# A change to a kernel

A Trainium2 kernel in raw Bass. Each change is traced through the code before it is run; then its result is given, and at the end why.

## The inputs

From the reference program:

~~~python
kernel_name = 'mk_adj_resnorm_d2_adj_256_1ca573'
~~~

The reference program's inputs, by name, type and shape:

~~~text
x: float32 [8, 2048, 256]
adj: float32 [8, 2048, 2048]
L0_gnn_weight: float32 [256, 256]
L0_gnn_bias: float32 [256]
L1_gnn_epsilon: float32 []
L1_gnn_W1: float32 [256, 1024]
L1_gnn_b1: float32 [1024]
L1_gnn_rms_weight: float32 [1024]
L1_gnn_W2: float32 [1024, 256]
L1_gnn_b2: float32 [256]
~~~

## The kernel

This version passes the check below. Parts that the changes do not touch are left out, as marked.

~~~python
from contextlib import ExitStack
import concourse.bass as bass
from concourse import mybir
F32 = mybir.dt.float32
F32R = mybir.dt.float32r
ALU = mybir.AluOpType
ACT = mybir.ActivationFunctionType
P = 128
QUADS = 4
QP = P // QUADS
LN_EPS = 1e-5
DEG_EPS = 1e-5
RMS_EPS = 1e-6
FILL = 2
def build(nc, x, adj, w0, bias0, eps, w1, b1, rms_w, w2, b2, y):
    B, N, D = x.shape
    H = w1.shape[1]
    NT = N // P
    CH = 512
    NJ = N // CH
    TPC = CH // P
    DK = D // P
    HK = H // P
    QW = N // QUADS
    UT = 2
    UPC = NT // UT
    UNITS = 2 * NJ * UPC
    RING = 3
    assert D == 256 and QW == CH and UPC == 8 and TPC == QUADS and DK == 2
# ... lines 30 to 34 left out
    agg_scratch = nc.dram_tensor("agg_scratch", [B * NJ, P, DK * CH], F32)
    x1_scratch = nc.dram_tensor("x1_scratch", [B * NJ, P, TPC * D], F32)
    with ExitStack() as both:
        def keep(name, shape, dt=F32):
            return both.enter_context(nc.sbuf_tensor(name, shape, dt))
        def keep_sem(name):
            return both.enter_context(nc.semaphore(name))
# ... lines 42 to 46 left out
        w1s = in_at("w1s", [P, 2, DK, H], 0, F32R)
        w2s = in_at("w2s", [P, HK, 2, D], 2, F32R)
        agg_raw = in_at("agg_raw", [P, 2, DK, CH], 4)
        agg_in = in_at("agg_in", [P, 2, 2, DK, CH], 14, F32R)
        x1_offset = nc.sbuf_base
        x1 = keep("x1", [P, 2 * TPC, D])
# ... lines 53 to 55 left out
        agg = keep("agg", [P, 2, DK, CH], F32R)
        agg_rows = nc.alloc_sbuf_tensor_at("agg_rows", [P, QUADS, CH], F32, offset=agg_offset)
# ... lines 58 to 62 left out
        psum = [both.enter_context(nc.psum_tensor(f"bank{i}", [P, CH], F32)) for i in range(8)]
        shared = locals()
        aggregate(nc, shared)
        dense(nc, shared)
POOL_UNITS = ((1, 3, 5, 7), (1, 3), (3,), (2, 5), (3, 7), (2, 6), (2, 6), (1, 3, 6))
DVE_SUMS = (13,)
PART_TILES = 8
LATE_TILES = 2
FOLD_AT = (7, 2)
DEG_AT = (7, 5)
PART_AT = {(5, 2): [0], (5, 4): [1], (5, 6): [2], (6, 0): [3], (6, 2): [4], (6, 4): [5], (6, 6): [6], (7, 0): [7]}
NODE_LOAD_AT = {(1, 4): [8], (1, 7): [9], (2, 3): [10], (2, 6): [11], (3, 2): [12], (3, 5): [13], (4, 1): [14], (4, 4): [15]}
NODE_SUM_AT = {(1, 7): [8], (2, 3): [9], (2, 6): [10], (3, 2): [11], (3, 5): [12], (4, 1): [13], (4, 4): [14], (4, 7): [15]}
T_AT = {(5, 2): [0], (5, 4): [1], (5, 6): [2], (6, 0): [3], (6, 2): [4], (6, 4): [5], (6, 6): [6], (7, 0): [7],
        (7, 2): [8], (7, 5): [9], (8, 0): [10], (8, 2): [11], (8, 4): [12], (8, 7): [13]}
LATE_T_AT = {(1, 1): [14], (1, 4): [15]}
# ... lines 79 to 88 stand in the diff
X1_FEAT_AT = {(3, 3): [0], (3, 4): [1], (3, 5): [2], (3, 6): [3], (4, 2): [4], (4, 3): [5], (4, 6): [6], (4, 7): [7]}
def aggregate(nc, g):
    B, N, D, NT, CH, NJ, TPC, DK, UT, UPC, UNITS, RING = (
        g[k] for k in ("B", "N", "D", "NT", "CH", "NJ", "TPC", "DK", "UT", "UPC", "UNITS", "RING"))
    adj_rows, adj_nodes, x_rows, x_pairs, agg_scratch, x1_scratch = (
        g[k] for k in ("adj_rows", "adj_nodes", "x_rows", "x_pairs", "agg_scratch", "x1_scratch"))
    ident, psum, at, w1s, w2s, x1, x1_rows, sum_rows, agg_raw, agg, agg_rows = (
        g[k] for k in ("ident", "psum", "at", "w1s", "w2s", "x1", "x1_rows", "sum_rows", "agg_raw", "agg", "agg_rows"))
    b1_sb, rms_sb, agg_stored, agg_here, w_ready = (
        g[k] for k in ("b1_sb", "rms_sb", "agg_stored", "agg_here", "w_ready"))
    last_batch = B - 1
    CPB = 2 * NJ
    LU = NJ * UPC
    XS = 4
    X1S = 2 * TPC
    PAIRS = NT // UT
    with ExitStack() as ctx:
        def sb(name, shape, dt=F32):
            return ctx.enter_context(nc.sbuf_tensor(name, shape, dt))
        def sem(name):
            return ctx.enter_context(nc.semaphore(name))
        feat_offset = nc.sbuf_base
        feat = sb("feat", [P, NT, 2, D], F32R)
        unit_hi = sb("unit_hi", [P, RING, UT * CH], F32R)
        unit_lo = sb("unit_lo", [P, RING, UT * CH], F32R)
        w0s = sb("w0s", [P, DK, 2, D], F32R)
        fold = sb("fold", [P, P])
        bias = sb("bias", [P, D])
        eps_sb = sb("eps_sb", [P, 1])
        third = sb("third", [P, QUADS, CH])
        x_in = third[:, 0:2, :].rearrange("p q (s d) -> p (q s) d", d=D)
        part = sb("part", [P, NT, QUADS])
        sums = sb("sums", [P, NT])
        deg = sb("deg", [P, NT])
        dinv = sb("dinv", [P, NT])
        minus_half = sb("minus_half", [P, NT])
        wait_here = sb("wait_here", [P, 1])
        ln_eps = sb("ln_eps", [P, TPC])
        stats = sb("stats", [P, 6])
        mean_var = sb("mean_var", [P, TPC, 2])
        var_eps = sb("var_eps", [P, TPC])
        rstd = sb("rstd", [P, TPC])
        w0_in = sum_rows[:, 0:DK * D].rearrange("p (k d) -> p k d", d=D)
# ... lines 132 to 138 stand in the diff
                                             offset=feat_offset + i * QUADS * CH * 4)[:, :, :] for i in range(4)]
        feat_x = nc.alloc_sbuf_tensor_at("feat_x", [P, NT, 2, D], F32, offset=feat_offset)
        places = [third[:, :, :], x1_rows[:, :, :], agg_rows[:, :, :], *feat_rows,
                  sum_rows[:, :].rearrange("p (q f) -> p q f", q=QUADS)]
# ... lines 143 to 149 stand in the diff
        sum_rows_in = sem("sum_rows_in")
        x_loaded = [sem(f"x_loaded{s}") for s in range(XS)]
        x_pair_in = [sem(f"x_pair_in{p}") for p in range(PAIRS)]
        consts_in = sem("consts_in")
        pool_consts = sem("pool_consts")
        w0_hi = sem("w0_hi")
        w0_ready = sem("w0_ready")
        act_summed = sem("act_summed")
        dve_summed = sem("dve_summed")
        node_summed = sem("node_summed")
        transposed = sem("transposed")
        sums_folded = sem("sums_folded")
        deg_ready = sem("deg_ready")
        dinv_ready = sem("dinv_ready")
# ... lines 164 to 166 left out
        unit_free = sem("unit_free")
# ... lines 168 to 170 left out
        agg_lo = sem("agg_lo")
        w_in = sem("w_in")
        w_hi = sem("w_hi")
        y_ready = sem("y_ready")
        biased = sem("biased")
        summed = sem("summed")
        stats_done = sem("stats_done")
        var_ready = sem("var_ready")
        veps_ready = sem("veps_ready")
        rstd_ready = sem("rstd_ready")
        x1_ready = sem("x1_ready")
        x1_stored = [sem(f"x1_stored{h}") for h in range(2)]
        eps_added = sem("eps_added")
        block = ctx.enter_context(nc.Block())
        def over_batches(eng, body):
# ... lines 186 to 192 stand in the diff
            c, u = unit_of(b, slot_c, slot_u)
            j = c % NJ
            return at[:, UT * u:UT * u + UT, j * CH:(j + 1) * CH]
        def ring_view(ring, b, c, u):
            return ring[:, (b * UNITS + c * UPC + u) % RING, :].rearrange("p (t n) -> p t n", t=UT)
        def pool_splits(c, u):
            return u in POOL_UNITS[c]
        def pool_units(n):
            return sum(pool_splits(v // UPC, v % UPC) for v in range(n))
        POOL_TOTAL = pool_units(UNITS)
        def wait_lo(eng, b, n):
            p = pool_units(n)
            if n - p:
                eng.wait_ge(dve_lo, b * (UNITS - POOL_TOTAL) + n - p)
            if p:
                eng.wait_ge(pool_lo, b * POOL_TOTAL + p)
# ... lines 209 to 218 left out
            assert s == place_of(k, True) and k == max(n for n in range(NT) if FIRST_PLACES[n] == s)
            assert k == max(n for n in range(NT) if LATER_PLACES[n] == s)
            return rows_in[s], (FIRST_PLACES.count(s) + b * LATER_PLACES.count(s)) * 16 * QUADS
        def x_here(b, t):
            return x_loaded[t % XS], (b * (NT // XS) + t // XS + 1) * 16 * QUADS
        def rows_view(k, first):
            return places[place_of(k, first)]
        ACT_TILES = NT - len(DVE_SUMS)
        def first_sums(k):
            d = sum(n <= k for n in DVE_SUMS)
            if k in DVE_SUMS:
                return dve_summed, d
            return act_summed, k + 1 - d
# ... lines 232 to 239 stand in the diff
                return [u - 5]
            if c == 2 and u == 0:
                return [TPC - 1]
# ... lines 243 to 249 stand in the diff
                return [u - 4]
            if 2 <= c < NJ and 3 <= u < 7:
# ... lines 252 to 267 stand in the diff
                return [NJ - 1]
            return []
        @block.sync
        def _(sp):
            sp.dma_start(w0_in, g["w0"].rearrange("(k p) d -> p k d", p=P)).then_inc(consts_in, 16)
            sp.dma_start(bias[:, :], g["bias0"].to_broadcast([P, D])).then_inc(consts_in, 16)
            sp.dma_start(eps_sb[:, :], g["eps"].to_broadcast([P, 1])).then_inc(consts_in, 16)
            with nc.allow_non_contiguous_dma(reason="a hidden unit's bias and weight go to its partition"):
                sp.dma_start(b1_sb[:, :], g["b1"].rearrange("(h p) -> p h", p=P)).then_inc(consts_in, 16)
                sp.dma_start(rms_sb[:, :], g["rms_w"].rearrange("(h p) -> p h", p=P)).then_inc(consts_in, 16)
            def wait_all(*waits):
                for semaphore, value in waits:
                    sp.wait_ge(semaphore, value)
# ... lines 281 to 286 left out
            def load_first(k):
                before = max((n for n in range(k) if place_of(n, True) == place_of(k, True)), default=None)
                if place_of(k, True) == SUM_PLACE and before is None:
                    load_rows(0, k, True, (w0_ready, 1))
                elif before is None:
# ... lines 292 to 294 left out
            def load_later(b, k):
                s = place_of(k, False)
                before = max((n for n in range(k) if place_of(n, False) == s), default=None)
                if before is not None and before < PART_TILES:
                    load_rows(b + 1, k, False, (transposed, (b + 1) * NT + before + 1), later_sums(b + 1, before))
                elif before is not None:
# ... lines 301 to 322 left out
            def load_x(b, t):
                src = [x_rows[b, t, q] for q in range(QUADS)]
                if t < XS:
# ... lines 326 to 328 left out
                else:
                    wait_all((summed, b * NT + t - XS + 2))
                for q in range(QUADS):
                    sp.dma_start(x_in[QP * q:QP * (q + 1), t % XS, :], src[q]).then_inc(x_loaded[t % XS], 16)
# ... lines 333 to 345 left out
            def body(b, is_last):
                for c in range(1, CPB + 1):
                    for u in range(UPC):
                        if (c, u) == (1, 0):
                            for t in range(XS):
                                load_x(b, t)
                        for t in (NODE_LOAD_AT if b else FIRST_NODE_LOAD_AT).get((c, u), []) if not is_last else []:
                            load_nodes(b, t)
                        for t in scaled_at(b, c, u):
                            if t + XS < NT:
                                load_x(b, t + XS)
# ... lines 357 to 360 left out
                        for k in ROWS_AT.get((c, u), []):
                            load_later(b, k)
                        for p in X_PAIR_AT.get((c, u), []):
                            load_x_pair(b + 1, p, (unit_free, b * UNITS + (CPB - 1) * UPC + p + 1 + RING))
                if is_last:
                    load_for_dense()
            def load_for_dense():
# ... lines 368 to 373 left out
                wait_lo(sp, last_batch, LU + (NJ - 1) * UPC + 3)
# ... lines 375 to 383 left out
        def _(act):
# ... lines 385 to 396 left out
            def sum_part(b, k):
                act.wait_ge(*rows_here(b + 1, k, False))
                act.wait_ge(act_summed, ACT_TILES + b * PART_TILES + k)
                for q in range(QUADS):
                    last = act.activation(y_ps[q][:, :], rows_view(k, False)[:, q, :], ACT.Copy,
# ... lines 402 to 407 left out
            def split_x(b, t):
# ... lines 409 to 412 left out
                act.wait_ge(x_pair_in[t // UT], (b + 1) * 16 * QUADS)
                act.activation(feat[:, t, 0, :], feat_x[:, t, 1, :], ACT.Copy,
                               scale=dinv[:, t:t + 1]).then_inc(feat_hi, 1)
            def split_x1(b, t):
                act.wait_ge(unit_free, b * UNITS + LU - UPC + t // UT + 1 + RING)
                act.wait_ge(x1_ready, b * NT + t + 1)
                act.copy(feat[:, t, 0, :], x1[:, t % X1S, :]).then_inc(feat_hi, 1)
            def split_unit(b, c, u):
                chunk, part_of = unit_of(b, c, u)
                if chunk < NJ and part_of == 0:
                    act.wait_ge(transposed, b * NT + TPC * (chunk + 1))
                if c >= NJ and u == 0:
                    act.wait_ge(eps_added, b * NJ + c - NJ + 1)
# ... lines 426 to 432 stand in the diff
                        act.wait_ge(agg_stored[p], (b * (NJ // 2) + 1) * 16)
                elif c <= NJ:
                    act.wait_ge(y_ready, b * NT + TPC * c)
                elif c > NJ + 1:
# ... lines 437 to 445 stand in the diff
                act.dma_start(agg_scratch[b * NJ + (c - NJ)],
                              agg_rows[:, DK * (c % 2):DK * (c % 2 + 1), :].rearrange("p k n -> p (k n)"))\
                    .then_inc(agg_stored[c % 2], 16)
            for stored in agg_stored:
                act.sem_inc(stored, 16)
            act.wait_ge(consts_in, 5 * 16)
            act.copy(w0s[:, :, 0, :], w0_in).then_inc(w0_hi, 1)
            def sum_tiles(*tiles):
                for k in tiles:
                    sum_first(k)
            def split_group(g):
                for t in range(TPC * g, TPC * (g + 1)):
                    split_x(0, t)
            def slots(*numbers):
                for n in numbers:
                    split_unit(0, n // UPC, n % UPC)
            sum_tiles(0, 1, 2, 3)
            split_group(0)
            slots(0, 1)
            sum_tiles(4, 5, 6, 7)
            split_group(1)
            slots(2, 3)
            sum_tiles(8)
            slots(4)
            sum_tiles(9)
            slots(5)
            sum_tiles(10)
            slots(6)
            sum_tiles(11)
            slots(7)
# ... lines 476 to 486 stand in the diff
                        split_x(b, t)
                split_unit(b, c % CPB, u)
            def body(b, is_last):
                for c in range(1, CPB):
# ... lines 491 to 498 stand in the diff
                            for t in range(UT * p, UT * (p + 1)):
                                split_x1(b, t)
                        split_unit(b, c, u)
                        if not is_last:
                            for p in X_FEAT_AT.get((c, u), []):
                                for t in range(UT * p, UT * (p + 1)):
                                    split_x(b + 1, t)
                            for k in PART_AT.get((c, u), []):
                                sum_part(b, k)
                            for t in (NODE_SUM_AT if b else FIRST_NODE_SUM_AT).get((c, u), []):
                                sum_nodes(b, t)
                        elif c == CPB - 1 and u == 2:
                            act.wait_ge(w_in, 2 * 16)
                            wait_lo(act, b, LU + (NJ - 1) * UPC + 2)
                            act.copy(w1s[:, 0, :, :], w1_in).then_inc(w_hi, 1)
                            act.copy(w2s[:, :, 0, :], w2_in).then_inc(w_hi, 1)
                if is_last:
                    split_agg(b, CPB - 1)
                    store_agg(b, CPB - 1)
                    return
                for u in range(UPC):
                    if u == 2:
                        split_agg(b, CPB - 1)
                    if u == 3:
                        store_agg(b, CPB - 1)
                    unit(b + 1, CPB, u)
            over_batches(act, body)
        @block.gpsimd
        def _(pool):
# ... lines 528 to 540 left out
            def split_unit(b, c, u):
                pool.wait_ge(hi_ready, b * UNITS + c * UPC + u + 1)
                pool.tensor_tensor(ring_view(unit_lo, b, c, u), at_unit(b, c, u),
                                   ring_view(unit_hi, b, c, u).bitcast(F32), ALU.subtract).then_inc(pool_lo, 1)
            def invert(b):
                pool.wait_ge(deg_ready, b + NJ + 1)
                pool.tensor_tensor(dinv[:, :], deg[:, :], minus_half[:, :], ALU.pow).then_inc(dinv_ready, 1)
            def add_bias(b, t):
                pool.wait_ge(*x_here(b, t))
                pool.tensor_tensor(x_in[:, t % XS, :], x_in[:, t % XS, :], bias[:, :], ALU.add).then_inc(biased, 1)
            def find_rstd(b, j):
                pool.wait_ge(var_ready, b * NJ + j + 1)
                pool.tensor_tensor(var_eps[:, :], mean_var[:, :, 1], ln_eps[:, :], ALU.add).then_inc(veps_ready, 1)
                pool.wait_ge(veps_ready, b * NJ + j + 1)
                pool.tensor_tensor(rstd[:, :], var_eps[:, :], minus_half[:, 0:TPC], ALU.pow).then_inc(rstd_ready, 1)
            def invert_group(g):
                tiles = slice(TPC * g, TPC * (g + 1))
                pool.wait_ge(deg_ready, g + 1)
                pool.tensor_tensor(dinv[:, tiles], deg[:, tiles], minus_half[:, tiles], ALU.pow).then_inc(dinv_ready, 1)
            def slots(first, end):
                for n in range(first, end):
                    if pool_splits(n // UPC, n % UPC):
                        split_unit(0, n // UPC, n % UPC)
            invert_group(0)
            slots(0, 2)
# ... lines 566 to 573 stand in the diff
                        if (c, u) == DEG_AT and not is_last:
                            invert(b)
                        for j in normalised_at(b, c, u):
# ... lines 577 to 583 stand in the diff
                        split_unit(b + 1, 0, u)
            over_batches(pool, body)
        @block.vector
        def _(dve):
            dve.sem_inc(summed, 1)
            dve.sem_inc(agg_lo, 2)
            def transpose_rows(b, k, first):
                if k < NT - LATE_TILES:
                    dve.wait_ge(*rows_here(b, k, first))
                else:
                    dve.wait_ge(*late_rows_here(b, k))
                if b == 0 and k >= NT - LATE_TILES:
                    dve.wait_ge(act_summed, ACT_TILES)
                src = rows_view(k, first).rearrange("p q (t c) -> p q t c", c=QP)
# ... lines 598 to 605 left out
            def split_x(b, t):
                dve.wait_ge(feat_hi, b * 2 * NT + t + 1)
                dve.scalar_tensor_tensor(feat[:, t, 1, :], feat_x[:, t, 1, :], dinv[:, t:t + 1],
# ... lines 609 to 614 left out
            def split_unit(b, c, u):
                if pool_splits(c, u):
                    return
                dve.wait_ge(hi_ready, b * UNITS + c * UPC + u + 1)
                dve.tensor_tensor(ring_view(unit_lo, b, c, u), at_unit(b, c, u),
                                  ring_view(unit_hi, b, c, u).bitcast(F32), ALU.subtract).then_inc(dve_lo, 1)
            def find_group(g):
                dve.wait_ge(sums_folded, g + 1)
                tiles = slice(TPC * g, TPC * (g + 1))
                folded = fold_ps[:, TPC * g * QUADS:TPC * (g + 1) * QUADS].rearrange("p (t q) -> p t q", q=QUADS)
                for q in range(QUADS):
                    rows = slice(q * QP, (q + 1) * QP)
                    last = dve.tensor_scalar(deg[rows, tiles], folded[rows, :, q], DEG_EPS, None, op0=ALU.add)
                last.then_inc(deg_ready, 1)
            def find_deg(b, tiles):
                dve.wait_ge(sums_folded, b + NJ)
                folded = fold_ps[:, 0:tiles * QUADS].rearrange("p (t q) -> p t q", q=QUADS)
                for q in range(QUADS):
                    rows = slice(q * QP, (q + 1) * QP)
                    last = dve.tensor_scalar(deg[rows, 0:tiles], folded[rows, :, q], DEG_EPS, None, op0=ALU.add)
                if tiles < NT:
                    dve.wait_ge(node_summed, b * NODE_TILES)
                    last = dve.tensor_scalar(deg[:, tiles:NT], sums[:, tiles:NT], DEG_EPS, None, op0=ALU.add)
                last.then_inc(deg_ready, 1)
            def split_agg(b, c):
                if c >= NJ:
# ... lines 641 to 647 stand in the diff
            dve.tensor_tensor(w0s[:, :, 1, :], w0_in, w0s[:, :, 0, :].bitcast(F32), ALU.subtract)\
                .then_inc(w0_ready, 1)
            def transpose_tiles(*tiles):
                for k in tiles:
                    sum_first(k)
                    transpose_rows(0, k, True)
            def split_group(g):
                for t in range(TPC * g, TPC * (g + 1)):
                    split_x(0, t)
            def slots(*numbers):
                for n in numbers:
                    split_unit(0, n // UPC, n % UPC)
            transpose_tiles(0, 1, 2, 3)
            find_group(0)
            split_group(0)
            slots(0, 1)
            transpose_tiles(4, 5, 6, 7)
            find_group(1)
            split_group(1)
            slots(2, 3)
            transpose_tiles(8)
            slots(4)
            transpose_tiles(9)
            slots(5)
            transpose_tiles(10)
            slots(6)
            transpose_tiles(11)
            slots(7)
            find_group(2)
# ... lines 677 to 687 stand in the diff
                        split_x(b, t)
                split_unit(b, c % CPB, u)
            def body(b, is_last):
                def add_up(t):
                    if t == X1S or t == X1S + TPC:
                        h = (t - X1S) // TPC
                        dve.wait_ge(x1_stored[h], (b * (NJ // 2) + 1) * 16)
                    if t == 0:
                        dve.wait_ge(transposed, (b + 1) * NT)
                    if t >= X1S:
                        dve.wait_ge(feat_lo, b * 2 * NT + NT + t - X1S + 1)
# ... lines 699 to 705 stand in the diff
                    dve.wait_ge(stats_done, b * NT + t + 1)
                    dve.memset(wait_here[:, :], 0.0)
                    last = dve.bn_aggr(mean_var[:, t % TPC, :], stats[:, :])
                    if t % TPC == TPC - 1:
                        last.then_inc(var_ready, 1)
                def normalise(j):
                    dve.wait_ge(rstd_ready, b * NJ + j + 1)
                    for i in range(TPC):
                        t = TPC * j + i
# ... lines 715 to 721 stand in the diff
                    first = TPC * j * step
                    diags = flat[:, first:first + tiles * step].rearrange("p (t w) -> p t w", w=step)[:, :, 0:P]
                    last = dve.scalar_tensor_tensor(diags, ident[:, :].unsqueeze(1).to_broadcast([P, tiles, P]),
                                                    eps_sb[:, 0:1], diags, op0=ALU.mult, op1=ALU.add)
                    if tiles < TPC:
                        t = TPC * j + tiles
                        diag = at[:, t, t * P:(t + 1) * P]
                        last = dve.scalar_tensor_tensor(diag, ident[:, :], eps_sb[:, 0:1], diag, op0=ALU.mult,
                                                        op1=ALU.add)
                    last.then_inc(eps_added, 1)
                def later_rows(k):
                    if k % TPC == 0:
                        wait_lo(dve, b, LU + UPC * (k // TPC + 1))
                    transpose_rows(b + 1, k, False)
                for c in range(1, CPB):
# ... lines 737 to 746 stand in the diff
                            normalise(i)
                        for p in X1_FEAT_AT.get((c, u), []):
                            for t in range(UT * p, UT * (p + 1)):
                                split_x1(b, t)
                        split_unit(b, c, u)
                        for k in (LATE_T_AT if b else FIRST_LATE_T_AT).get((c, u), []):
                            transpose_rows(b, k, False)
                        if not is_last:
                            if (c, u) == DEG_AT:
                                find_deg(b + 1, PART_TILES)
                            for p in X_FEAT_AT.get((c, u), []):
                                for t in range(UT * p, UT * (p + 1)):
                                    split_x(b + 1, t)
                            for k in T_AT.get((c, u), []):
                                later_rows(k)
                        elif c == CPB - 1 and u == 4:
# ... lines 763 to 768 left out
                if is_last:
                    split_agg(b, CPB - 1)
                    return
                for u in range(UPC):
                    if u == 2:
                        split_agg(b, CPB - 1)
                    unit(b + 1, CPB, u)
                    for k in T_AT.get((CPB, u), []):
# ... lines 777 to 779 left out
        def _(pe):
            pe.sem_inc(unit_free, RING)
# ... lines 782 to 784 left out
                pe.matmul(fold_ps[:, 0:tiles * QUADS], fold[:, :], part[:, 0:tiles, :].rearrange("p t q -> p (t q)"),
                          start=True, stop=True).then_inc(sums_folded, 1)
            def fold_group(g):
                pe.wait_ge(*first_sums(max(k for k in range(TPC * (g + 1)) if k not in DVE_SUMS)))
                if any(k < TPC * (g + 1) for k in DVE_SUMS):
                    pe.wait_ge(dve_summed, sum(k < TPC * (g + 1) for k in DVE_SUMS))
                tiles = slice(TPC * g, TPC * (g + 1))
                pe.matmul(fold_ps[:, TPC * g * QUADS:TPC * (g + 1) * QUADS], fold[:, :],
                          part[:, tiles, :].rearrange("p t q -> p (t q)"), start=True, stop=True)\
                    .then_inc(sums_folded, 1)
            def body(b, is_last):
                def times_w(j):
                    pe.wait_ge(agg_hi, b * NJ + j + 1)
# ... lines 798 to 833 stand in the diff
                                for part_of in range(2):
                                    pe.matmul(outs[ob], feat[:, t, part_of, ob * P:(ob + 1) * P], hi[:, tt, :],
                                              start=(t == 0 and part_of == 0), stop=False)
                        n = c * UPC + u + 1
                        if pool_splits(c, u):
                            pe.wait_ge(pool_lo, b * POOL_TOTAL + pool_units(n))
                        else:
                            pe.wait_ge(dve_lo, b * (UNITS - POOL_TOTAL) + n - pool_units(n))
                        for tt in range(UT):
                            t = UT * pair + tt
                            for ob in range(DK):
                                last = pe.matmul(outs[ob], feat[:, t, 0, ob * P:(ob + 1) * P], lo[:, tt, :],
                                                 start=False, stop=(t == NT - 1))
                        last.then_inc(unit_free, 1)
            over_batches(pe, body)
def dense(nc, g):
    B, D, H, CH, NJ, TPC, DK, HK = (g[k] for k in ("B", "D", "H", "CH", "NJ", "TPC", "DK", "HK"))
    agg_scratch, x1_scratch, y_rows = g["agg_scratch"], g["x1_scratch"], g["y_rows"]
    ident, psum, in_at, w1s, w2s, agg_in, agg_raw, b1_sb, rms_sb, agg_stored, agg_here, w_ready = (
        g[k] for k in ("ident", "psum", "in_at", "w1s", "w2s", "agg_in", "agg_raw", "b1_sb", "rms_sb", "agg_stored", "agg_here",
                       "w_ready"))
    NC = B * NJ
    with ExitStack() as ctx:
        def sb(name, shape, dt=F32):
            return ctx.enter_context(nc.sbuf_tensor(name, shape, dt))
        def sem(name):
            return ctx.enter_context(nc.semaphore(name))
        b2_sb = sb("b2_sb", [P, D])
# ... lines 862 to 865 left out
        x1_in = sb("x1_in", [P, 2, TPC, D])
# ... lines 867 to 873 left out
        out = sb("out", [P, 2, TPC, D])
# ... lines 875 to 878 left out
        h_ps = psum[0:2]
        o_ps = psum[2:6]
        sq_ps = psum[6]
        r_ps = psum[7]
# ... lines 883 to 933 left out
        def _(sp):
            sp.dma_start(b2_sb[:, :], g["b2"].to_broadcast([P, D])).then_inc(b2_in, 16)
# ... lines 936 to 961 left out
        def _(act):
            def split_agg(m, o):
                act.wait_ge(agg_here[o % 2], (used(m, o) + 1) * 16)
                wait(act, h_done, (NJ * m + o - 1) * HK)
                act.copy(agg_in[:, o % 2, 0, :, :], agg_raw[:, o % 2, :, :]).then_inc(ahi_ready, 1)
            def activate(m, o, h):
# ... lines 968 to 973 left out
                act.copy(s_hi[:, h, :], cur).then_inc(shi_ready, 1)
            split_agg(0, 0)
# ... lines 976 to 988 left out
            def step(m, o):
                i = NJ * m + o
                if there(m, o, 0):
                    for h in range(HK):
                        if h == 4 and there(m, o, -1):
                            split_agg(*((m, o + 1) if o + 1 < NJ else (m + 1, 0)))
# ... lines 995 to 1042 left out
        def _(dve):
# ... lines 1044 to 1058 left out
            def split_agg(m, o):
                dve.wait_ge(ahi_ready, NJ * m + o + 1)
                dve.tensor_tensor(agg_in[:, o % 2, 1, :, :], agg_raw[:, o % 2, :, :],
                                  agg_in[:, o % 2, 0, :, :].bitcast(F32), ALU.subtract).then_inc(agg_split, 1)
            split_agg(0, 0)
# ... lines 1064 to 1067 left out
            def add_up(m, o, t):
# ... lines 1069 to 1077 left out
                if i < NC - 2:
                    dve.tensor_tensor(v, bank[:, 0:D], x1_in[:, o % 2, t, :], ALU.add).then_inc(half_added, 1)
                    dve.wait_ge(half_added, n + 1)
                    dve.tensor_tensor(v, v, bank[:, D:2 * D], ALU.add).then_inc(o_read, 1)
                else:
# ... lines 1083 to 1086 left out
                    dve.tensor_tensor(v, bank[:, 0:D], x1_in[:, o % 2, t, :], ALU.add).then_inc(o_read, 1)
# ... lines 1088 to 1094 left out
            def step(m, o):
# ... lines 1096 to 1108 left out
                if there(m, o, -1):
                    split_agg(*((m, o + 1) if o + 1 < NJ else (m + 1, 0)))
# ... lines 1111 to 1129 left out
        def _(pe):
# ... lines 1131 to 1147 left out
            def step(m, o):
# ... lines 1149 to 1155 left out
                if there(m, o, 0):
                    for h in range(HK):
                        wait(pe, h_ready, i * HK + h - 1)
                        bank = h_ps[h % 2][:, :]
                        cols = slice(h * P, (h + 1) * P)
                        for k in range(DK):
                            pe.matmul(bank, w1s[:, 0, k, cols], a_hi[:, k, :], start=(k == 0), stop=False)
                            pe.matmul(bank, w1s[:, 0, k, cols], a_lo[:, k, :], start=False, stop=False)
                            last = pe.matmul(bank, w1s[:, 1, k, cols], a_hi[:, k, :], start=False, stop=(k == DK - 1))
# ... lines 1165 to 1169 left out
                if there(m, o, 2) and i < NC:
                    if i == 2:
                        pe.wait_ge(w_ready, 2)
                    for h in range(HK):
                        pe.wait_ge(slo_ready, (i - 2) * HK + h + 1)
                        for t in range(TPC):
                            if h == 0:
                                wait(pe, o_read, (i - 3) * TPC + t + 1)
                            cols = slice(t * P, (t + 1) * P)
                            pe.matmul(o_ps[t][:, :], s_hi[:, h, cols], w2s[:, h, :, :].rearrange("p s d -> p (s d)"),
                                      start=(h == 0), stop=False)
                            last = pe.matmul(o_ps[t][:, 0:D], s_lo[:, h, cols], w2s[:, h, 0, :],
# ... lines 1182 to 1185 left out
            def product(banks, h, t):
                cols = slice(t * P, (t + 1) * P)
                for s in range(2):
                    pe.matmul(banks[t][:, 0:D], s_hi[:, h, cols], w2s[:, h, s, :], start=(h == 0 and s == 0), stop=False)
                return pe.matmul(banks[t][:, 0:D], s_lo[:, h, cols], w2s[:, h, 0, :], start=False, stop=(h == HK - 1))
# ... lines 1191 to 1257 left out
~~~

## The check

Each version is built for the chip and then run in the instruction-level simulator with its race detector on. The run must end, and the outputs must be finite and agree with the reference within bounds. A version can fail by a data race, a semaphore race, a deadlock, NaN or inf, wrong values, a read of memory that it has not written, or a refusal by the build. The simulator fills memory that was never written with NaN and refuses most reads of bytes that still belong to an earlier tile. The race detector takes semaphore waits and drains, with what follows from them, as order. Queue order serves between TensorE's matmuls and transposes, except in the row-tile case below; on another engine it does not order a compute instruction's write after an earlier compute instruction's read, whatever the distance. It also counts as data races, when nothing orders them, two engines on one PSUM bank and 32-partition quadrant, reads included; two matmuls from different row tiles of one tiling mode into one bank and quadrant; and two Pool instructions in which different Q7 cores both read or both write the same 16 partitions, the cores being counted from each operand's start partition. A wait on an engine's compute instruction covers its earlier compute instructions. Most reads of SBUF or PSUM bytes last written under another tensor's name are refused, padding included.

## Change 1, to the kernel above

~~~diff
--- before.py
+++ after.py
@@ -79,10 +79,20 @@
 ROWS_AT = {(4, 5): [0], (5, 0): [1], (5, 1): [2], (5, 2): [3], (5, 4): [4], (5, 6): [5], (6, 0): [6], (6, 2): [7],
            (6, 4): [8], (6, 6): [9], (7, 0): [10], (7, 2): [11], (7, 4): [12], (8, 0): [13], (8, 2): [14], (8, 7): [15]}
 FIRST_ORDER = ((0, 0), (0, 1), (0, 2), (0, 3), (1, 0), (1, 1), (1, 2), (1, 3), (0, 4), (0, 5), (1, 4), (1, 5),
-               (0, 6), (0, 7), (1, 6), (1, 7))
-FIRST_NODE_LOAD_AT = {**NODE_LOAD_AT, (1, 7): [], (2, 1): [9], (2, 3): [], (2, 4): [10], (2, 6): [], (2, 7): [11]}
-FIRST_NODE_SUM_AT = {**NODE_SUM_AT, (1, 7): [], (2, 1): [8], (2, 3): [], (2, 4): [9], (2, 6): [], (2, 7): [10]}
-FIRST_LATE_T_AT = {(1, 5): [15], (1, 7): [14]}
+               (2, 0), (2, 1), (2, 2), (2, 3), (2, 4), (2, 5), (0, 6), (0, 7), (1, 6), (1, 7), (2, 6), (2, 7))
+FIRST_NODE_LOAD_AT = {(2, 3): [8], (2, 6): [9], (3, 1): [10], (3, 4): [11], (3, 6): [12], (4, 1): [13], (4, 4): [14],
+                      (4, 6): [15]}
+FIRST_NODE_SUM_AT = {(2, 6): [8], (3, 1): [9], (3, 4): [10], (3, 6): [11], (4, 1): [12], (4, 4): [13], (4, 6): [14],
+                     (5, 1): [15]}
+FIRST_LATE_T_AT = {(2, 3): [15], (2, 5): [14]}
+FIRST_BIAS_AT = {(2, 5): [0, 1], (2, 6): [2, 3], (3, 1): [4, 5], (3, 2): [6, 7], (3, 4): [8, 9], (3, 5): [10, 11]}
+FIRST_SCALE_AT = {(2, 7): [0, 1], (3, 0): [2, 3], (3, 2): [4, 5], (3, 3): [6, 7], (3, 5): [8, 9], (3, 6): [10, 11]}
+FIRST_NORM_AT = {(3, 1): [0], (3, 4): [1], (3, 7): [2]}
+FIRST_STORE_AT = {(3, 2): [0], (3, 5): [1], (4, 0): [2]}
+FIRST_AGG_AT = {(2, 6): 0, (3, 0): 1, (3, 2): 2}
+FIRST_W_AT = {(2, 6): 0, (3, 1): 1, (3, 4): 2}
+FIRST_EPS_AT = {(2, 6): [0], (3, 3): [1], (5, 2): [2], (5, 5): [3]}
+FIRST_DONE = (20, 22, 24)
 EPS_AT = {(2, 3): [0], (3, 3): [1], (5, 2): [2], (5, 5): [3]}
 X_PAIR_AT = {(7, 1): [0], (7, 2): [1], (7, 3): [2], (7, 4): [3], (7, 5): [4], (7, 6): [5], (7, 7): [6, 7]}
 X_FEAT_AT = {(8, u): [u] for u in range(8)}
@@ -132,7 +142,7 @@
         w1_in = x1[:, :, :].rearrange("p (k i) n -> p k (i n)", k=DK)
         w2_in = sum_rows[:, :].rearrange("p (h d) -> p h d", d=D)
         spare = at[:, 0:2 * QUADS, (NT - LATE_TILES) * P:N]
-        agg_ps = [[psum[2 * s + ob] for ob in range(DK)] for s in range(2)]
+        agg_banks = [[psum[2 * s + ob] for ob in range(DK)] for s in range(3)]
         y_ps = psum[4:8]
         fold_ps = psum[7]
         feat_rows = [nc.alloc_sbuf_tensor_at(f"feat_rows{i}", [P, QUADS, CH], F32,
@@ -143,7 +153,7 @@
         THIRD, X1_PLACE, AGG_PLACE, FEAT_PLACE, SUM_PLACE = 0, 1, 2, 3, 7
         FIRST_PLACES = [3, 4, 5, 6, THIRD, AGG_PLACE, X1_PLACE, SUM_PLACE,
                         5, 6, SUM_PLACE, X1_PLACE, THIRD, AGG_PLACE, X1_PLACE, SUM_PLACE]
-        EARLY = LU // NJ + UPC // 2
+        EARLY = 18
         LATER_PLACES = [THIRD, SUM_PLACE, X1_PLACE] * 5 + [SUM_PLACE]
         NODE_TILES = NT - PART_TILES
         rows_in = [sem(f"rows_in{s}") for s in range(len(places))]
@@ -186,7 +196,19 @@
             for b in range(B):
                 body(b, b == last_batch)
         def unit_of(b, c, u):
-            return FIRST_ORDER[c * UPC + u] if b == 0 and c < 2 else (c, u)
+            return FIRST_ORDER[c * UPC + u] if b == 0 and c < 3 else (c, u)
+        def agg_ps(b, c):
+            return agg_banks[2 if (b, c) == (0, 2) else c % 2]
+        def y_tile(b, j, i):
+            return psum[6 + i // 2][:, i % 2 * D:(i % 2 + 1) * D] if b == 0 and j < 3 else y_ps[i][:, 0:D]
+        def agg_at(b, c, u):
+            if b == 0 and c <= 3:
+                return FIRST_AGG_AT.get((c, u))
+            return c - 1 if u == 2 else None
+        def w_at(b, c, u):
+            if b == 0 and c <= 3:
+                return FIRST_W_AT.get((c, u))
+            return c - 1 if 1 <= c <= NJ and u == (1 if c == NJ else 2) else None
         def early(b, c, u):
             return b == 0 and c * UPC + u < EARLY
         def at_unit(b, slot_c, slot_u):
@@ -232,8 +254,8 @@
         def later_sums(b, k):
             return act_summed, ACT_TILES + (b - 1) * PART_TILES + k + 1
         def scaled_at(b, c, u):
-            if b == 0 and c in (1, 2) and (c, u) < (2, 4):
-                return {(2, 1): [0, 1], (2, 2): [2, 3]}.get((c, u), [])
+            if b == 0 and c <= 3:
+                return FIRST_SCALE_AT.get((c, u), [])
             if c == NJ:
                 return [TPC * (c - 1) + i for i in {3: [0, 1], 4: [2, 3]}.get(u, [])]
             if c == 1 and u >= 5:
@@ -243,7 +265,9 @@
             if 2 <= c < NJ and u >= 4:
                 return [TPC * (c - 1) + u - 4]
             return []
-        def biased_at(c, u):
+        def biased_at(b, c, u):
+            if b == 0 and c <= 3:
+                return FIRST_BIAS_AT.get((c, u), [])
             if c == NJ:
                 return [TPC * (c - 1) + i for i in {1: [0, 1], 2: [2, 3]}.get(u, [])]
             if c == 1 and u >= 4:
@@ -252,16 +276,18 @@
                 return [TPC * (c - 1) + u - 3]
             return []
         def normalised_at(b, c, u):
-            if b == 0 and c == 2:
-                return [0] if u == 3 else []
+            if b == 0 and (c, u) < (4, 1):
+                return FIRST_NORM_AT.get((c, u), [])
+            if (b, c, u) == (0, 4, 1):
+                return []
             if 2 <= c <= NJ and u == 1:
                 return [c - 2]
             if c == NJ and u == 6:
                 return [NJ - 1]
             return []
         def stored_at(b, c, u):
-            if b == 0 and c == 2:
-                return [0] if u == 4 else []
+            if b == 0 and (c, u) < (4, 3):
+                return FIRST_STORE_AT.get((c, u), [])
             if 2 <= c <= NJ and u == 2:
                 return [c - 2]
             if c == NJ and u == 7:
@@ -426,7 +452,7 @@
                 act.wait_ge(unit_free, b * UNITS + c * UPC + u + 1)
                 act.copy(ring_view(unit_hi, b, c, u), at_unit(b, c, u)).then_inc(hi_ready, 1)
             def split_agg(b, c):
-                act.wait_ge(unit_free, b * UNITS + (UPC * (c + 1) if b or c else 2 * UPC - 2) + RING)
+                act.wait_ge(unit_free, b * UNITS + (FIRST_DONE[c] if b == 0 and c < 3 else UPC * (c + 1)) + RING)
                 if c == 0:
                     act.wait_ge(transposed, NT - LATE_TILES)
                     for p in range(2):
@@ -437,9 +463,9 @@
                     act.wait_ge(agg_stored[c % 2], (b * (NJ // 2) + (c - NJ) // 2 + 1) * 16)
                 for ob in range(DK):
                     if c < NJ:
-                        last = act.copy(agg[:, 0, ob, :], agg_ps[c % 2][ob][:, :])
+                        last = act.copy(agg[:, 0, ob, :], agg_ps(b, c)[ob][:, :])
                     else:
-                        last = act.copy(agg_rows[:, DK * (c % 2) + ob, :], agg_ps[c % 2][ob][:, :])
+                        last = act.copy(agg_rows[:, DK * (c % 2) + ob, :], agg_ps(b, c)[ob][:, :])
                 last.then_inc(agg_hi if c < NJ else agg_lo, 1)
             def store_agg(b, c):
                 act.wait_ge(agg_lo, b * CPB + c + 3)
@@ -476,11 +502,13 @@
             split_group(2)
             slots(8, 9)
             sum_tiles(12)
-            slots(10)
+            slots(10, 11)
             sum_tiles(14)
-            slots(11)
+            slots(12, 13)
             sum_tiles(15)
+            slots(14, 15)
             split_group(3)
+            slots(16, 17)
             def unit(b, c, u):
                 for p in X_FEAT_AT.get((c, u), []) if c == CPB else []:
                     for t in range(UT * p, UT * (p + 1)):
@@ -491,8 +519,8 @@
                     for u in range(UPC):
                         if early(b, c, u):
                             continue
-                        if u == (2 if b or c > 1 else 6):
-                            split_agg(b, c - 1)
+                        if agg_at(b, c, u) is not None:
+                            split_agg(b, agg_at(b, c, u))
                         if c > NJ and u == 3:
                             store_agg(b, c - 1)
                         for p in X1_FEAT_AT.get((c, u), []):
@@ -566,8 +594,9 @@
             invert_group(1)
             slots(2, 8)
             invert_group(2)
-            slots(8, 12)
+            slots(8, 15)
             invert_group(3)
+            slots(15, 18)
             def body(b, is_last):
                 for c in range(1, CPB):
                     for u in range(UPC):
@@ -577,7 +606,7 @@
                             find_rstd(b, j)
                         if pool_splits(c, u) and not early(b, c, u):
                             split_unit(b, c, u)
-                        for t in biased_at(c, u):
+                        for t in biased_at(b, c, u):
                             add_bias(b, t)
                 if not is_last:
                     for u in POOL_UNITS[0]:
@@ -641,7 +670,7 @@
                     return
                 dve.wait_ge(agg_hi, b * NJ + c + 1)
                 for ob in range(DK):
-                    last = dve.tensor_tensor(agg[:, 1, ob, :], agg_ps[c % 2][ob][:, :],
+                    last = dve.tensor_tensor(agg[:, 1, ob, :], agg_ps(b, c)[ob][:, :],
                                              agg[:, 0, ob, :].bitcast(F32), ALU.subtract)
                 last.then_inc(agg_lo, 1)
             dve.wait_ge(w0_hi, 1)
@@ -677,11 +706,13 @@
             split_group(2)
             slots(8, 9)
             transpose_tiles(12)
-            slots(10)
+            slots(10, 11)
             transpose_tiles(13)
-            slots(11)
+            slots(12, 13, 14)
             find_group(3)
+            slots(15)
             split_group(3)
+            slots(16, 17)
             def unit(b, c, u):
                 for p in X_FEAT_AT.get((c, u), []):
                     for t in range(UT * p, UT * (p + 1)):
@@ -699,7 +730,7 @@
                     x1_t = x1[:, t % X1S, :]
                     dve.wait_ge(biased, b * NT + t + 1)
                     dve.wait_ge(y_ready, b * NT + t + 1)
-                    dve.scalar_tensor_tensor(x1_t, y_ps[t % TPC][:, 0:D], dinv[:, t:t + 1], x_in[:, t % XS, :],
+                    dve.scalar_tensor_tensor(x1_t, y_tile(b, t // TPC, t % TPC), dinv[:, t:t + 1], x_in[:, t % XS, :],
                                              op0=ALU.mult, op1=ALU.add).then_inc(summed, 1)
                     dve.wait_ge(summed, b * NT + t + 2)
                     dve.bn_stats(stats[:, :], x1_t).then_inc(stats_done, 1)
@@ -715,7 +746,7 @@
                         dve.tensor_scalar(x1[:, t % X1S, :], x1[:, t % X1S, :], mean_var[:, i, 0:1], rstd[:, i:i + 1],
                                           op0=ALU.subtract, op1=ALU.mult).then_inc(x1_ready, 1)
                 def add_eps(j):
-                    wait_lo(dve, b, UPC * (j + 1) if b or j else 2 * UPC)
+                    wait_lo(dve, b, FIRST_DONE[j] if b == 0 and j < 3 else UPC * (j + 1))
                     step = N + P
                     flat = at[:, :, :].rearrange("p t n -> p (t n)")
                     tiles = TPC if j + 1 < NJ else TPC - 1
@@ -737,10 +768,10 @@
                     for u in range(UPC):
                         if early(b, c, u):
                             continue
-                        for j in EPS_AT.get((c, u), []):
+                        for j in (EPS_AT if b else FIRST_EPS_AT).get((c, u), []):
                             add_eps(j)
-                        if u == (2 if b or c > 1 else 6):
-                            split_agg(b, c - 1)
+                        if agg_at(b, c, u) is not None:
+                            split_agg(b, agg_at(b, c, u))
                         for t in scaled_at(b, c, u):
                             add_up(t)
                         for i in normalised_at(b, c, u):
@@ -798,36 +829,44 @@
                     if j == 0:
                         pe.wait_ge(deg_ready, NJ)
                     pe.wait_ge(summed, b * NT + TPC * j + 1)
+                    if b == 0 and j < 3:
+                        pe.wait_ge(agg_lo, b * CPB + j + 3)
                     for i in range(TPC):
                         cols = slice(i * P, (i + 1) * P)
                         for k in range(DK):
                             for s in range(2):
-                                pe.matmul(y_ps[i][:, 0:D], agg[:, 0, k, cols], w0s[:, k, s, :],
+                                pe.matmul(y_tile(b, j, i), agg[:, 0, k, cols], w0s[:, k, s, :],
                                           start=(k == 0 and s == 0), stop=False)
+                        if b == 0 and j < 3:
+                            add_low(j, i)
+                    if b == 0 and j < 3:
+                        return
                     pe.wait_ge(agg_lo, b * CPB + j + 3)
                     for i in range(TPC):
-                        cols = slice(i * P, (i + 1) * P)
-                        for k in range(DK):
-                            last = pe.matmul(y_ps[i][:, 0:D], agg[:, 1, k, cols], w0s[:, k, 0, :],
-                                             start=False, stop=(k == DK - 1))
-                        last.then_inc(y_ready, 1)
+                        add_low(j, i)
+                def add_low(j, i):
+                    cols = slice(i * P, (i + 1) * P)
+                    for k in range(DK):
+                        last = pe.matmul(y_tile(b, j, i), agg[:, 1, k, cols], w0s[:, k, 0, :],
+                                         start=False, stop=(k == DK - 1))
+                    last.then_inc(y_ready, 1)
                 for c in range(CPB):
                     for u in range(UPC):
-                        if b == 0 and (c, u) in ((0, 0), (0, 2), (1, 0), (1, 4)):
-                            fold_group(((0, 0), (0, 2), (1, 0), (1, 4)).index((c, u)))
-                        if u == (7 if b == 0 and c == 1 else 1 if c == NJ else 2) and 1 <= c <= NJ:
-                            times_w(c - 1)
+                        if b == 0 and (c, u) in ((0, 0), (0, 2), (1, 0), (1, 7)):
+                            fold_group(((0, 0), (0, 2), (1, 0), (1, 7)).index((c, u)))
+                        if w_at(b, c, u) is not None:
+                            times_w(w_at(b, c, u))
                         if (c, u) == FOLD_AT and not is_last:
                             pe.wait_ge(*later_sums(b + 1, PART_TILES - 1))
                             fold_sums(PART_TILES)
                         chunk, pair = unit_of(b, c, u)
-                        if pair == 0:
+                        if pair == 0 and (b, chunk) != (0, 2):
                             pe.wait_ge(agg_lo, b * CPB + chunk + 1)
                         pe.wait_ge(hi_ready, b * UNITS + c * UPC + u + 1)
                         if chunk % NJ == 0:
                             pe.wait_ge(feat_lo, b * 2 * NT + chunk // NJ * NT + UT * (pair + 1))
                         hi, lo = ring_view(unit_hi, b, c, u), ring_view(unit_lo, b, c, u)
-                        outs = [agg_ps[chunk % 2][ob][:, :] for ob in range(DK)]
+                        outs = [agg_ps(b, chunk)[ob][:, :] for ob in range(DK)]
                         for tt in range(UT):
                             t = UT * pair + tt
                             for ob in range(DK):
~~~

### Trace

1. The hunks in order.
 - Tables: `FIRST_ORDER` grows to 24 slots, and new first-batch tables schedule bias, scale, norm, store, agg, w and eps. `FIRST_DONE = (20, 22, 24)`.
 - `agg_ps` becomes `agg_banks`, three pairs: banks 0-1, 2-3, 4-5.
 - `EARLY` becomes 18.
 - New or widened helpers: `unit_of` for c < 3, `agg_ps(b, c)`, `y_tile` (banks 6 and 7, two tiles per bank, for b == 0 and j < 3), `agg_at`, `w_at`.
 - `scaled_at`, `biased_at`, `normalised_at`, `stored_at` use the tables in batch 0.
 - ACT: `split_agg` threshold and banks, prologue slots up to 17.
 - Pool: prologue slots and `biased_at(b, c, u)`.
 - DVE: `split_agg`, prologue, `add_up` reading `y_tile`, `add_eps`.
 - PE: `times_w` with `add_low` per tile, `fold_group` 3 moved to (1, 7), `agg_lo` wait dropped for chunk 2 of batch 0.

2. `FIRST_ORDER` by slot: 0-3 are (0,0)-(0,3), 4-7 (1,0)-(1,3), 8-9 (0,4)-(0,5), 10-11 (1,4)-(1,5), 12-17 (2,0)-(2,5), 18-19 (0,6)-(0,7), 20-21 (1,6)-(1,7), 22-23 (2,6)-(2,7). Chunk 0 ends after 20 slots, chunk 1 after 22, chunk 2 after 24. `FIRST_DONE` agrees.

3. Does the prologue deadlock? ACT slot n waits `unit_free` >= n+1 with 3 given at the start, so unit n-3 must be done. ACT issues sum 15 after slots 12 and 13, then 14 and 15, which need units 11 and 12. PE's `fold_group(3)` stands before slot 15 and needs units up to 14 issued. Unit 14 needs its low part: slot 14 is (1, 6), not in `POOL_UNITS[1]` = (1, 3), so DVE makes it, in `slots(12, 13, 14)` before `find_group(3)`. Pool makes slots 9 and 11 in `slots(8, 15)` before `invert_group(3)`. DVE slot 15 and `split_group(3)` follow. ACT slots 16 and 17 need units 13 and 14. No cycle appears.

4. Are the columns and features ready? Slot 12 is (2, 0), where ACT waits `transposed` >= 12; DVE transposes tiles 0-11 before slot 7. Slots 16-17 use node tiles 8-11, whose low features PE waited for at slots 8-9. Slots 18-19 are chunk 0 and carry their own `feat_lo` wait. This holds.

5. Chunk 2 now accumulates in banks 4-5 from slot 12, with the `agg_lo` wait skipped. Who else touches these banks then? `sum_part` writes `y_ps[q]`, but starts at (5, 2). Where ACT's `sum_first(k)` puts its main output is in lines left out; sum 15 is issued after slots 12 and 13, so a write to banks 4-5 there would be a conflict. The printed lines do not decide this.

6. Chunk 3 of batch 0 takes `agg_banks[1]`, banks 2-3, and waits `agg_lo` >= 0 + 3 + 1 = 4. The counter starts at 2 and reaches 4 when DVE has split chunk 1. DVE does that at (3, 0), and PE has chunk 3's pair 0 at (3, 0). ACT's `split_agg` 1 at (3, 0) waits 22 units, all issued earlier on PE. This closes.

7. Next, `times_w(0)`, at PE slot (2, 6). It waits `agg_hi` >= 1, `deg_ready` >= 4, `summed` >= 1 (given at the start) and `agg_lo` >= 3. ACT and DVE split chunk 0 at (2, 6) before their unit 22, with ACT needing units up to 19. It can start.

8. The shape of the new products: `y_tile(0, j, i)` is `psum[6 + i // 2][:, i % 2 * D:(i % 2 + 1) * D]` with D = 256. Tile 0 is bank 6 columns 0-255, tile 1 bank 6 columns 256-511, tiles 2 and 3 the halves of bank 7.
 Does the second `start=True` in a bank destroy the first group? The Trainium skill's PSUM page says a first matmul clears the written bits of the whole 2 KiB bank, not the data. Here `add_low(j, i)` finishes tile i before tile i+1 starts, so nothing is added to tile 0 afterwards. The values survive.

9. When is tile 0 read? `add_low` ends each tile with `last.then_inc(y_ready, 1)`, so `y_ready` is 1 after tile 0. PE goes straight on to tile 1's matmuls in bank 6; no wait stands between them in the `for i in range(TPC)` loop. DVE's `add_up(0)` waits `dve.wait_ge(y_ready, b * NT + t + 1)`, that is 1, and `biased` >= 1, then runs `scalar_tensor_tensor` on `y_tile(b, 0, 0)`, bank 6 columns 0-255, all 128 partitions.
 So DVE may read bank 6 while PE writes its other half in the same quadrants. The PSUM page states that such a pair collides even at disjoint columns, and must be guarded per bank and quadrant.

10. Does some other wait hold DVE back until tile 1 is done? `FIRST_SCALE_AT` puts `add_up(0)` at (2, 7). Before it DVE passes (2, 6): `add_eps(0)`, which waits low parts of 20 slots, `split_agg(0)` on `agg_hi`, and unit 22 on `hi_ready` >= 23. ACT's unit 22 needs `unit_free` for unit 19 only. PE runs `times_w(0)` before unit 22, so none of these comes after tile 1. The `transposed` >= 16 wait for t == 0 is met by DVE itself. `biased` comes from Pool, which waits the x load. No order from tile 1's matmuls to this read exists, nor from the read to those matmuls.

11. The same pair recurs for j = 2: `add_up(8)` waits `y_ready` >= 9 while that chunk's tile 1 enters bank 6, and `add_up(10)` waits `y_ready` >= 11 while its tile 3 enters bank 7. Between chunks `summed` >= TPC * j + 1 orders reuse correctly: for j = 1 the value 5 means four sums beyond the starting 1. Only the within-bank pairs are open. Previously `y_ps[i]` gave each tile its own bank, so an increment per tile was enough.

12. Forecast: data values and waiting counts look sound, but the first product of batch 0 leaves DVE's read of bank 6 unordered with PE's writes of tile 1 into that bank. The detector counts this as a data race, and the missing order holds on every schedule. The possible ACT conflict in banks 4-5 would fall in the same class.

Verdict before the run: it fails with a data race (chance of passing: 5 in 100).

### Result

The version failed with a data race.

~~~text
PsumBankConflict: PSUM bank conflict (core 0): DVE READ(bank6) and the earlier PE WRITE(bank6) both use PSUM bank 6, partitions 0-31, and nothing orders them: the earlier instruction is PE instruction #280 and engine DVE is only synchronized with PE instructions through #274.
Prior Instruction I-8946 :  PE Matmult out=[dt.float32@bank6_set+256:[[512, 128], [1, 256]]] in=[dt.float32r@w0s_set+512:[[1024, 128], [1, 256]], dt.float32r@agg_set+1664:[[2048, 128], [1, 128]]] start_tensor_calc=False stop_tensor_calc=True tile_size=(128, 128) tile_position=(0, 0)  update:S[y_ready]++1
Current Instruction I-5619 : DVE TensorScalarPtr wait:S[y_ready]>=1 out=[dt.float32@x1_set:[[2048, 128], [1, 256]]] in=[dt.float32@bank6_set:[[512, 128], [1, 256]], dt.float32@dinv_set:[[16, 128], [1, 1]], dt.float32@third_set:[[2048, 128], [1, 256]]] op0=AluOpType.mult reverse0=False op1=AluOpType.add reverse1=False apply_transpose=False is_tensor_scalar_addr=False is_scalar_tensor_tensor=True is_tensor_tensor_scan=False negate_second_output=False  update:S[summed]++1
~~~

## Trying a fix

Steps 9 to 11 found this fault. PE #274 ends tile 0 and raises `y_ready` to 1, all that DVE's I-5619 waits for. PE #280, I-8946, ends tile 1 at `bank6_set+256`. Each read must wait for its bank's second tile.

~~~diff
--- before.py
+++ after.py
@@ -730,5 +730,5 @@
                     x1_t = x1[:, t % X1S, :]
                     dve.wait_ge(biased, b * NT + t + 1)
-                    dve.wait_ge(y_ready, b * NT + t + 1)
+                    dve.wait_ge(y_ready, b * NT + (t | 1 if b == 0 and t < 3 * TPC else t) + 1)
                     dve.scalar_tensor_tensor(x1_t, y_tile(b, t // TPC, t % TPC), dinv[:, t:t + 1], x_in[:, t % XS, :],
                                              op0=ALU.mult, op1=ALU.add).then_inc(summed, 1)
~~~

Tiles 0 and 1 now wait for `y_ready` >= 2, tiles 2 and 3 for 4, and likewise for j = 1 and 2. PE reaches both increments of a bank without needing a sum of that chunk, so no cycle arises. The next chunk's `summed` wait protects reuse of banks 6 and 7. The remaining risk is a hidden fault in the new batch-0 schedule, such as a load or place wait in left-out lines; the printed waits close. Chance of passing: 83 in 100.

The patched version passed the check.

The run confirms that waiting for the bank's second tile is enough in the simulator; the patched version was not run on a chip. This is a cure: even tiles wait one increment more, odd tiles wait as before, and only the forbidden overlap of a read with its neighbour's matmuls goes. "Each read must wait" is too strong: for the reported pair, a wait in PE before tile 1, for tile 0's read, would also supply an order.

## Why change 1 failed

The Trainium skill's PSUM page sets the rule: TensorE writes and VectorE reads are kept apart by bank and quadrant, not by column. Before the change `y_ps[i]` gave each tile its own bank, so one increment per tile was enough. On a chip an overlap in time would raise a collision error and could return wrong data, even at disjoint columns. Not run on a chip.

The trace in hindsight. The forecast was right. Step 9 decided it, by setting the per-tile `y_ready` increment against two tiles in one bank; step 10 checked the other DVE waits and found none that follows tile 1. Step 5 rested on left-out lines, the output of `sum_first`, and left a conflict in banks 4-5 open. The patched version keeps those lines and that third bank pair, so its pass settles the doubt for the simulator. It also bears out step 3 on deadlock and step 6 on the reuse of banks 2-3. The later pairs named in step 11 are covered by the same wait.

To carry over. When a change packs several matmul outputs into one PSUM bank, check that the reader is ordered against every matmul into that bank and quadrant, not only against the one that finishes the columns it reads.
